# A change to a kernel

A Trainium2 kernel in raw Bass. Each change is traced through the code before it is run; then its result is given, and at the end why.

## The inputs

The reference program's inputs, by name, type and shape:

~~~text
x: float32 [8, 256, 256]
ctx_1024: float32 [8, 256, 256]
g_xattn: float32 [2]
g_ffn: float32 [2]
L0_ffn_gate_w: float32 [32, 256]
L0_ffn_gate_bias: float32 [32]
L0_ffn_w_gate: float32 [32, 128, 256]
L0_ffn_w_up: float32 [32, 128, 256]
L0_ffn_w_down: float32 [32, 256, 128]
L0_ffn_sh_gate: float32 [256, 256]
L0_ffn_sh_up: float32 [256, 256]
L0_ffn_sh_down: float32 [256, 256]
L1_xattn_Wq: float32 [256, 256]
L1_xattn_bq: float32 [256]
L1_xattn_Wk: float32 [256, 256]
L1_xattn_bk: float32 [256]
L1_xattn_Wv: float32 [256, 256]
L1_xattn_bv: float32 [256]
L1_xattn_Wo: float32 [256, 256]
L1_xattn_bo: float32 [256]
L1_ffn_gate_w: float32 [2, 256]
L1_ffn_w1: float32 [2, 256, 1024]
L1_ffn_b1: float32 [2, 1024]
L1_ffn_w2: float32 [2, 1024, 256]
L1_ffn_b2: float32 [2, 256]
L1_ffn_sw1: float32 [256, 1024]
L1_ffn_sb1: float32 [1024]
L1_ffn_sw2: float32 [1024, 256]
L1_ffn_sb2: float32 [256]
~~~

## The kernel

This version passes the check below. Parts that the changes do not touch are left out, as marked.

~~~python
from contextlib import ExitStack
import concourse.bass as bass
from concourse import mybir
F32 = mybir.dt.float32
F16 = mybir.dt.float16
BF16 = mybir.dt.bfloat16
I32 = mybir.dt.int32
ALU = mybir.AluOpType
ACT = mybir.ActivationFunctionType
AX = mybir.AxisListType
ds = bass.ds
P = 128
B, S, D = 8, 256, 256
TOK = B * S
NT = TOK // P
KC = D // P
CH = 512
NC = TOK // CH
CT = CH // P
E, INNER, GROUPS, TOP_GROUPS, TOP_K = 32, 128, 8, 4, 8
# ... lines 21 to 23 left out
EW = 3 * D
HEADS, DH, WINDOW = 16, 16, 64
SPAN = P + WINDOW
HIDDEN, SOURCES = 1024, 3
BLOCKS = SOURCES * HIDDEN // P
UB = HIDDEN // P
# ... lines 30 to 32 left out
LAST = FIRST + STEPS2 * UB
# ... lines 34 to 40 stand in the diff
WS = 64.0
# ... lines 42 to 44 left out
NEG = -1e30
# ... lines 46 to 52 left out
R_G, R_BIAS = 0, 4
R_BV = R_BIAS + E
R_BO = R_BV + D
R_B2 = R_BO + D
ROWS = R_B2 + SOURCES * D
# ... lines 58 to 63 left out
        self.engine, self.sem, self.at = engine, sem, 0
    def inc(self, ins):
        ins.then_inc(self.sem, 1)
        self.at = self.at + 1
        return ins
    def wait(self):
        self.engine.wait_ge(self.sem, self.at)
def since(engine, sem, count):
    if not isinstance(count, int) or count > 0:
        engine.wait_ge(sem, count)
def flat(t):
    return t[:, :, :].rearrange("p a n -> p (a n)")
def one(a):
    return a.rearrange("p a n -> p (a n)")
def two_layers(nc, x, ctx_in, ctxT_in, wexp, wrest, rows_in, cols_in, out):
    st = ExitStack()
    with st:
        def sb(name, shape, dt=F32):
            return st.enter_context(nc.sbuf_tensor(name, shape, dt))
        def sem(name):
            return st.enter_context(nc.semaphore(name))
# ... lines 85 to 89 left out
        X = sb("X", [P, NT, D])
        TM = sb("TM", [P, NT, D])
        rows = sb("rows", [P, ROWS])
# ... lines 93 to 95 left out
        ident = sb("ident", [P, D])
        identb = sb("identb", [P, P], BF16)
        decs = sb("decs", [P, 2, D])
# ... lines 99 to 101 left out
        mean = sb("mean", [P, NT])
        veps = sb("veps", [P, NT])
        rstd = sb("rstd", [P, NT])
# ... lines 105 to 108 left out
        shift = sb("shift", [P, NT])
# ... lines 110 to 113 left out
        wr_hi, wr_lo = big[:, 0:REST], big[:, REST:2 * REST]
# ... lines 115 to 121 left out
        ew_hi = sb("ew_hi", [P, 2, EW], F16)
        ew_lo = sb("ew_lo", [P, 2, EW], F16)
        pc_raw = sb("pc_raw", [P, PW])
        act_s = sb("act_s", [P, 2, CH])
        prod = sb("prod", [P, 2, CH])
        H_hi = sb("H_hi", [P, 4, CH], F16)
# ... lines 128 to 135 left out
        maskb = sb("maskb", [P, 2, 2 * SPAN], BF16)
        headsel = sb("headsel", [P, HEADS, P], BF16)
        slot4 = sb("slot4", [P, 4])
        waiter = sb("waiter", [P, 1])
        slotm = sb("slotm", [P, 1])
        bq4 = sb("bq4", [P, 4])
        bkc = sb("bkc", [P, 4])
        qa = sb("qa", [P, 3, 4 * S], F16)
        tgb = sb("tgb", [P, 2, D])
        nm = sb("nm", [P, 2, HEADS])
        LOW_ROWS = 32
        nmT = sb("nmT", [P, 2 * P], BF16)
        rc = sb("rc", [P, 2, HEADS // 2])
# ... lines 149 to 172 left out
        tile_no, before, ones16 = wide[:, 0:8 * TILES], wide[:, 8 * TILES:8 * TILES + P], \
# ... lines 174 to 209 left out
        rows_st = flat(H_hi)[:, 1024:2048].bitcast(F32).rearrange("p (h d) -> p h d", h=2)
# ... lines 211 to 213 left out
        piece_room = ([pc_raw[:, :], one(ew_raw[:, :, :])[:, 0:PW]] * 2
                      + [one(ew_raw[:, :, :])[:, 0:PW]] + [flat(TM)[:, n * PW:n * PW + PW] for n in range(3)]
                      + ([one(ew_raw[:, :, :])[:, 0:PW]] + [flat(TM)[:, n * PW:n * PW + PW] for n in range(3)]) * 2)
        def room_sem(n):
            return n % 2 if n < 4 else 2 + n % 4
# ... lines 219 to 240 stand in the diff
        A_V = A_K + KC * QD
        A_O = A_V + KC * D
        ps = st.enter_context(nc.psum_tensor("ps", [P, 8, 512], F32))
# ... lines 244 to 253 left out
        shift_ready, odd_rows_ready = sem("shift_ready"), sem("odd_rows_ready")
# ... lines 255 to 263 left out
        turns = [Turn(f"turn{n}") for n in range(3)]
# ... lines 265 to 268 left out
        pc_hi_done, pc_split = sem("pc_hi_done"), sem("pc_split")
# ... lines 270 to 285 left out
        ctx_hi_done, ctx_split = sem("ctx_hi_done"), sem("ctx_split")
# ... lines 287 to 299 stand in the diff
        d_done, y_added = sem("d_done"), sem("y_added")
# ... lines 301 to 320 left out
        def at_step(table, b, n):
            return table.get((b, n)) if isinstance(b, int) else None
# ... lines 323 to 330 stand in the diff
            return n if n < 2 else 5 + (n - 2) % 3
        def later(i):
            return not isinstance(i, int) or i > 0
# ... lines 334 to 343 left out
        def within(b):
            return not isinstance(b, int) or b < B
        block = st.enter_context(nc.Block())
        @block.sync
        def _(sp):
# ... lines 349 to 378 left out
            sp.wait_ge(weights_ready, 1)
            sp.dma_start(ctx_raw, ctxT_in).then_inc(ctxT_loaded, 16)
# ... lines 381 to 386 left out
# ... lines 387 to 404 stand in the diff
                             H2[:, n, :, :]).then_inc(h_stored, 16)
            for n in range(B):
                if n == B - 2:
                    sp.wait_ge(y_added, 1)
                    sp.dma_start(x3_rows[:, 0:CT, :], X[:, 0:CT, :]).then_inc(x3_stored, 16)
                store_rows2(n)
            for c in range(1, NC):
                sp.wait_ge(y_added, c + 1)
                sp.dma_start(x3_rows[:, CT * c:CT * c + CT, :], X[:, CT * c:CT * c + CT, :]).then_inc(x3_stored, 16)
        @block.gpsimd
        def _(pool):
# ... lines 416 to 418 left out
            nc.gpsimd.affine_select(out=ident[:, 0:P], in_=ident[:, 0:P], pattern=[[-1, P]], base=0,
                                    channel_multiplier=1, compare_op=ALU.not_equal, fill=1.0).then_inc(ident_ready, 1)
            nc.gpsimd.memset(halfs[:, :], -0.5)
            pool.wait_ge(ident_ready, 1)
            nc.gpsimd.tensor_copy(identb[:, :], ident[:, 0:P]).then_inc(consts_ready, 1)
            def inverse_root(n, a=0, z=NT):
                pool.wait_ge(veps_ready, n)
# ... lines 426 to 432 stand in the diff
                step.inc(nc.gpsimd.affine_select(out=v, in_=v, pattern=[[0, 2], [-1, SPAN]],
                                                 base=WINDOW * (1 + qt), channel_multiplier=1,
                                                 compare_op=ALU.is_ge, fill=NEG))
                step.wait()
                step.inc(nc.gpsimd.affine_select(out=v, in_=v, pattern=[[0, 2], [1, SPAN]],
                                                 base=WINDOW * (1 - qt), channel_multiplier=-1,
# ... lines 439 to 445 left out
            def add_mixed(b):
                pool.wait_ge(mix_scaled, b + 1)
                xb = X[:, 2 * b:2 * b + 2, :]
                nc.gpsimd.tensor_tensor(xb, xb, TM[:, 2 * b:2 * b + 2, :], ALU.add).then_inc(x_mixed, 1)
            inverse_root(1, 0, HALF)
            for b in range(B):
# ... lines 452 to 455 left out
# ... lines 456 to 470 stand in the diff
                                        H16[:, 2 * n:2 * n + 2, 0:D], ALU.subtract).then_inc(rows_lo_done, 1)
            def set_lo(m):
                hi, lo = set_home(m)
                pool.wait_ge(raw_hi_done, m + 1)
                nc.gpsimd.tensor_tensor(lo, raw[m % RAWS], hi, ALU.subtract).then_inc(raw_split[m % RAWS], 1)
# ... lines 476 to 539 left out
            def keys_lo(b, par):
                pool.wait_ge(kh_done, b + 1)
# ... lines 542 to 548 stand in the diff
                xb = X[:, 2 * b:2 * b + 2, :]
                nc.gpsimd.tensor_tensor(xb, xb, tgb[:, 0, :].unsqueeze(1).broadcast_to([P, 2, D]), ALU.add)\
                    .then_inc(bias_added, 1)
            def rows2_lo(n):
                pool.wait_ge(r2_hi_done, n + 1)
                t, at = rows_home(n)
                nc.gpsimd.tensor_tensor(H2[:, n, :, D:2 * D], t[:, 2 * at:2 * at + 2, :],
                                        H2[:, n, :, 0:D], ALU.subtract).then_inc(r2_lo_done, 1)
            def attend(b, par):
# ... lines 558 to 570 left out
# ... lines 571 to 578 stand in the diff
# ... lines 579 to 668 left out
        def _(act):
# ... lines 670 to 788 left out
            def query(b):
# ... lines 790 to 796 left out
                nc.scalar.activation(qh, tq, ACT.Copy).then_inc(qh_done, 1)
            def key(b, par):
                act.wait_ge(k_done, b + 1)
                since(act, k_ready, b)
                for g in range(4):
                    last = nc.scalar.activation(tk[:, g * D:g * D + D],
                                                ps[:, 2 + g // 2, (g % 2) * D:(g % 2) * D + D],
                                                ACT.Identity, bias=bkc[:, g:g + 1], scale=1.0 / WS)
# ... lines 805 to 814 stand in the diff
                nc.scalar.activation(H2[:, n, :, 0:D], t[:, 2 * at:2 * at + 2, :], ACT.Copy)\
# ... lines 816 to 822 stand in the diff
                    act.wait_ge(sT_done, 8 * b + n + 1)
                    since(act, p_split, 8 * b + n - 3)
# ... lines 825 to 832 stand in the diff
                        turn_hi(turns[2], k, EARLY_BANK[k])
                if within(b + 2):
                    query_turn_hi(b + 2, par)
                probabilities_hi(b, 7)
# ... lines 837 to 842 stand in the diff
                    .then_inc(turns[1].hi_done, 1)
            act.wait_ge(bias_rows, 1)
# ... lines 845 to 859 stand in the diff
# ... lines 860 to 863 left out
            def relu(n):
# ... lines 865 to 870 left out
                else:
                    k, u = (n - FIRST) // UB, n % UB
                    act.wait_ge(route_step, BIASES)
                    nc.scalar.activation(act_s[:, n % 2, 0:SU], ps[:, n % 2, 0:SU], ACT.Relu,
                                         bias=bias2[:, k, u:u + 1], scale=1.0 / WS).then_inc(relu_done, 1)
            def turn2_hi(k):
                act.wait_ge(turns[2].turned, B + k + 1)
                since(act, h_done, FIRST + UB * (k - 1))
                nc.scalar.activation(gT2[:, k % 2, 0:KC, :], ps[:, 3, :].rearrange("p (k n) -> p k n", k=KC), ACT.Copy)\
# ... lines 880 to 887 stand in the diff
# ... lines 888 to 890 left out
        def _(dve):
# ... lines 892 to 1257 left out
            for n in range(2):
                dve.wait_ge(ctx_hi_done, n + 1)
                w = slice(n * TOK, n * TOK + TOK)
                nc.vector.tensor_tensor(one(uT_lo)[:, w], ctx_raw[:, w], one(uT_hi)[:, w], ALU.subtract)\
# ... lines 1262 to 1294 stand in the diff
                dve.wait_ge(bias_added, b + 1)
                xb = flat(X[:, ds(2 * b, 2), :])
                nc.vector.scalar_tensor_tensor(xb, ps[:, output_bank(b), :], tgw[:, 1:2], xb, ALU.mult, ALU.add)\
                    .then_inc(x_added, 1)
            def batch_stats(b):
                dve.wait_ge(x_added, b + 1)
# ... lines 1301 to 1331 stand in the diff
                for k in range(4 * (g % 2), 4 * (g % 2) + 4):
                    done = 16 * b + (g // 2) * TOP_K + k
                    since(dve, z_added, done)
                    xt = one(X[:, t, :])
                    nc.vector.scalar_tensor_tensor(xt, Z[:, (g // 2) * TOP_K + k, :], weight_of[:, t, k], xt,
                                                   ALU.mult, ALU.add).then_inc(z_added, 1)
            def query_moments(b):
                dve.wait_ge(z_added, 16 * b + 16)
                tile_stats(2 * b)
# ... lines 1341 to 1354 stand in the diff
                                        aT[:, par, 0, :, :], ALU.subtract).then_inc(turns[1].lo_done, 1)
            def attend(b, par):
# ... lines 1357 to 1376 stand in the diff
                        else:
# ... lines 1378 to 1383 left out
                    if k is not None:
# ... lines 1385 to 1403 stand in the diff
                                               ALU.mult, ALU.add).then_inc(floor_added, 1)
            STEPS = 9
            for g in range(4):
# ... lines 1407 to 1418 stand in the diff
                    add_rows(1, 2 + n)
                if n == 2:
                    query_moments(1)
# ... lines 1422 to 1435 stand in the diff
                for par in (1, 0):
                    step.at = base + 2 * STEPS * i + STEPS * (1 - par)
# ... lines 1438 to 1546 left out
            def turn2_lo(k):
                dve.wait_ge(turns[2].turned, B + k + 1)
                since(dve, h_done, FIRST + UB * (k - 1))
                nc.vector.tensor_copy(gT2[:, k % 2, KC:2 * KC, :], ps[:, 2, :].rearrange("p (k n) -> p k n", k=KC))\
                    .then_inc(turns[2].lo_done, 1)
# ... lines 1552 to 1557 left out
# ... lines 1558 to 1564 stand in the diff
# ... lines 1565 to 1601 left out
        def _(pe):
# ... lines 1603 to 1800 left out
            def by_group(t):
                return t.rearrange("p (g n) -> p g n", g=4)
            def score_rows(b, par, n):
                qt, gp, jp = n // 4, (n // 2) % 2, n % 2
                if n == 0:
                    pe.wait_ge(q_ready, b + 1)
                    pe.wait_ge(kh_done, b + 1)
# ... lines 1808 to 1822 stand in the diff
            def score_columns(b, par, n):
                g, jp = n // 2, n % 2
                if n == 0 and within(b + 1):
                    pe.wait_ge(tq_done, b + 2)
# ... lines 1827 to 1878 stand in the diff
                    pe.wait_ge(v_ready, B)
                    pe.wait_ge(x_added, b)
# ... lines 1881 to 1891 stand in the diff
                pe.wait_ge(pc_split, PIECES)
# ... lines 1893 to 1937 left out
            def hidden(n, at):
# ... lines 1939 to 1947 left out
                else:
                    q = (n - FIRST) // UB
                    pe.wait_ge(turns[2].hi_done, B + q + 1)
                    pe.wait_ge(turns[2].lo_done, B + q + 1)
# ... lines 1952 to 1955 left out
            def second(n, at):
                pe.wait_ge(h_split, n + 1)
                u = n % UB
                if n < FIRST:
# ... lines 1960 to 1968 stand in the diff
                    tiles, bank, w_hi, w_lo = CT, 4 + 2 * (c % 2), wr_hi[:, w], wr_lo[:, w]
# ... lines 1970 to 1975 left out
                for t in range(tiles):
                    c4 = slice(t * P, t * P + P)
                    last = three(ps[:, bank + t // 2, (t % 2) * D:(t % 2) * D + D], H_hi[:, n % 4, c4],
                                 H_lo[:, n % 4, c4], w_hi, w_lo, u == 0 and t % 2 == 0, u == UB - 1,
                                 skip_group_check=True)
                last.then_inc(d_done, 1)
            def first_hidden():
                pe.wait_ge(exp_done, 8 * B)
# ... lines 1984 to 2040 stand in the diff
            query_turn(0)
# ... lines 2042 to 2058 left out
            for n in range(LAST):
# ... lines 2060 to 2062 left out
                    hidden(n + 2, at)
# ... lines 2064 to 2070 stand in the diff
                    pe.wait_ge(gd_ready, 1)
                    pe.wait_ge(x_added, B)
                    pe.wait_ge(turns[2].lo_done, B - 2)
                    for k in range(B - 2):
                        gates(k)
                if n == HIGH_GATES:
                    pe.wait_ge(turns[2].lo_done, B)
# ... lines 2078 to 2082 left out
                    lists2()
# ... lines 2084 to 2091 stand in the diff
    import numpy as np
    c = np.ascontiguousarray
    def halves(w):
        return w.reshape(KC, P, -1).transpose(1, 0, 2).reshape(P, -1)
# ... lines 2096 to 2110 left out
    for w1, w2 in zip(firsts, seconds):
        for n in range(HIDDEN // P):
# ... lines 2113 to 2119 stand in the diff
    b1 = np.concatenate([a["L1_ffn_sb1"], a["L1_ffn_b1"].reshape(-1)]).reshape(BLOCKS, P).T
    cols = c(np.concatenate([a["L1_xattn_bq"][twice].reshape(4, P).T, a["L1_xattn_bk"][twice].reshape(4, P).T, b1,
# ... lines 2122 to 2134 left out
~~~

## The check

Each version is built for the chip and then run in the instruction-level simulator with its race detector on. The run must end, and the outputs must be finite and agree with the reference within bounds. A version can fail by a data race, a semaphore race, a deadlock, NaN or inf, wrong values, a read of memory that it has not written, or a refusal by the build. The simulator fills memory that was never written with NaN and refuses most reads of bytes that still belong to an earlier tile. The race detector takes semaphore waits and drains, with what follows from them, as order. Queue order serves between TensorE's matmuls and transposes, except in the row-tile case below; on another engine it does not order a compute instruction's write after an earlier compute instruction's read, whatever the distance. It also counts as data races, when nothing orders them, two engines on one PSUM bank and 32-partition quadrant, reads included; two matmuls from different row tiles of one tiling mode into one bank and quadrant; and two Pool instructions in which different Q7 cores both read or both write the same 16 partitions, the cores being counted from each operand's start partition. A wait on an engine's compute instruction covers its earlier compute instructions. Most reads of SBUF or PSUM bytes last written under another tensor's name are refused, padding included.

## Change 1, to the kernel above

~~~diff
--- before.py
+++ after.py
@@ -34,7 +34,8 @@
 ECOLS = UB * 2 * D
 QD = 2 * D
 W1_COLS = BLOCKS * 2 * D
-ATT_COLS = KC * (QD + QD + D + D)
+GRP = HEADS // 4
+ATT_COLS = KC * (QD + QD + D) + GRP * D
 REST = W1_COLS + ATT_COLS
 PIECES = 16
 PW = REST // PIECES
@@ -219,22 +220,22 @@
         def room_use(n):
             return n // 2 + 1 if n < 4 else n // 4
         PT = flat(TM)[:, 0:8 * 2 * SPAN].rearrange("p (n h q) -> p n h q", n=4, h=2)
-        HV = DH + 1
-        avs = flat(TM)[:, 8 * 2 * SPAN:8 * 2 * SPAN + HEADS * HV].rearrange("p (a h d) -> p a h d", a=2, h=8)
+        rB = flat(TM)[:, 8 * 2 * SPAN:8 * 2 * SPAN + CH]
         tq = sT_hi[:, 0, :].bitcast(F32)
         tk = sT_hi[:, 1, :].bitcast(F32)
         P_hi = one(sT_lo)[:, 0:8 * 2 * SPAN].rearrange("p (n h q) -> p n h q", n=4, h=2)
         qh = one(sT_lo)[:, 8 * 2 * SPAN:8 * 2 * SPAN + 1024]
         P_lo = flat(ew_raw).bitcast(F16).rearrange("p (n h q) -> p n h q", n=4, h=2)
-        qs = flat(H_hi)[:, 0:1024]
-        alone = [qa[:, n, :] for n in range(3)] + [pc_raw[:, 0:2 * S].bitcast(F16)]
+        qs = [flat(H_hi)[:, 0:1024], qa[:, 0, :]]
         kh = [flat(H_lo)[:, n * 1024:n * 1024 + 1024] for n in range(2)]
         kl = [flat(stage).bitcast(F16)[:, n * 1024:n * 1024 + 1024] for n in range(2)]
-        V2 = [flat(t)[:, 0:2 * HEADS * 2 * HV].rearrange("p (n d) -> p n d", d=2 * HV) for t in (ew_hi, ew_lo)]
+        V2 = [flat(t)[:, 0:2 * HEADS * 2 * DH].rearrange("p (n d) -> p n d", d=2 * DH) for t in (ew_hi, ew_lo)]
+        nm_parts = pc_raw[:, 0:P].bitcast(BF16).rearrange("p (t j r) -> p t j r", t=2, j=4)
+        ones32 = pc_raw[:, P:P + 16].bitcast(F16)
+        nm_sel = headsel[:, 0:GRP, :]
         vt = prod[:, 1, :]
-        cT = prod[:, 0, :].bitcast(F16).rearrange("p (s k n) -> p s k n", s=2, k=KC)
-        cT_hi, cT_lo = cT[:, 0, :, :], cT[:, 1, :, :]
-        cx = decs
+        cT_hi, cT_lo = (qa[:, n, :].rearrange("p (g n) -> p g n", g=GRP) for n in (1, 2))
+        cx = [flat(decs), prod[:, 0, :]]
         ctx_raw = flat(TM)
         A_Q = W1_COLS
         A_K = A_Q + KC * QD
@@ -287,13 +288,13 @@
         bias_rows, bias_added, bias2_added = sem("bias_rows"), sem("bias_added"), sem("bias2_added")
         q_done, k_done, v_done = sem("q_done"), sem("k_done"), sem("v_done")
         tq_done, tk_done, qh_done, kh_done = sem("tq_done"), sem("tk_done"), sem("qh_done"), sem("kh_done")
-        alone_zero, alone_loaded, v_hi_done = sem("alone_zero"), sem("alone_loaded"), sem("v_hi_done")
+        v_out, v_hi_done = sem("v_out"), sem("v_hi_done")
         q_ready, k_ready, v_ready = sem("q_ready"), sem("k_ready"), sem("v_ready")
         rows_done, max_done = sem("rows_done"), sem("max_done")
         nm_turned, nm_hi_done, nm_ready = sem("nm_turned"), sem("nm_hi_done"), sem("nm_ready")
         sT_done, exp_done = sem("sT_done"), sem("exp_done")
-        p_hi_done, p_split, av_done, av_read = sem("p_hi_done"), sem("p_split"), sem("av_done"), sem("av_read")
-        cx_ready, cx_turned, c_hi_done, c_split = sem("cx_ready"), sem("cx_turned"), sem("c_hi_done"), sem("c_split")
+        p_hi_done, p_split, av_done = sem("p_hi_done"), sem("p_split"), sem("av_done")
+        cx_ready, c_hi_done, c_split = sem("cx_ready"), sem("c_hi_done"), sem("c_split")
         o_done, x_added = sem("o_done"), sem("x_added")
         gd_ready, gate_step, route_step = sem("gd_ready"), sem("gate_step"), sem("route_step")
         h_done, relu_done, h_split = sem("h_done"), sem("relu_done"), sem("h_split")
@@ -323,8 +324,6 @@
         HALF = NT // 2
         EARLY = 4
         FFN_EARLY = 12
-        def context_bank(b):
-            return 5 if within(b + 1) else 3
         def output_bank(b):
             return 4 if within(b + 1) else 2
         def turn_bank(n):
@@ -387,18 +386,8 @@
             sp.wait_ge(ctx_split, 2)
             for n in range(5, 12):
                 load_piece(n, n - 3 if n >= 8 else 0)
-            def set_apart(b):
-                sp.wait_ge(q_ready, b + 1)
-                since(sp, exp_done, 8 * b)
-                for j in range(4):
-                    sl = slice(32 * j, 32 * j + 32)
-                    sp.dma_start(alone[j][sl, :], qs[sl, :]).then_inc(alone_loaded, 16)
-            sp.wait_ge(alone_zero, 1)
-            set_apart(0)
             for n in range(12, PIECES):
                 load_piece(n, n - 3)
-            for b in range(1, B):
-                set_apart(b)
             def store_rows2(n):
                 sp.wait_ge(r2_lo_done, n + 1)
                 sp.dma_start(h2_rows.rearrange("(p t) n -> p t n", t=NT)[:, 2 * n:2 * n + 2, :],
@@ -426,7 +415,6 @@
                 nc.gpsimd.tensor_tensor(rstd[:, a:z], veps[:, a:z], halfs[:, a:z], ALU.pow).then_inc(rstd_ready, 1)
             step.inc(nc.gpsimd.memset(maskb[:, :, :], 0.0))
             step.inc(nc.gpsimd.memset(slot4[:, :], 1.0))
-            nc.gpsimd.memset(nmT[:, :], 0.0)
             step.wait()
             for qt in range(2):
                 v = maskb[:, qt, :].rearrange("p (h q) -> p h q", h=2)
@@ -456,15 +444,13 @@
                 add_mixed(b)
             inverse_root(4, HALF, NT)
             def head_selector():
-                step.inc(nc.gpsimd.memset(headsel[:, :, :], 0.0))
-                step.wait()
-                for base in (0, -LOW_ROWS):
-                    step.inc(nc.gpsimd.affine_select(out=headsel[:, :, :], in_=headsel[:, :, :],
-                                                     pattern=[[-1, HEADS], [0, P]], base=base, channel_multiplier=1,
-                                                     compare_op=ALU.not_equal, fill=1.0))
-                    step.wait()
-                for t in alone[:3]:
-                    step.inc(nc.gpsimd.memset(t, 0.0))
+                step.inc(nc.gpsimd.memset(nm_sel, 0.0))
+                step.wait()
+                for row in range(0, P, GRP):
+                    if row % 32 < 2 * GRP:
+                        step.inc(nc.gpsimd.affine_select(out=nm_sel, in_=nm_sel, pattern=[[-1, GRP], [0, P]], base=-row,
+                                                         channel_multiplier=1, compare_op=ALU.not_equal, fill=1.0))
+                        step.wait()
             def rows_lo(n):
                 pool.wait_ge(rows_hi_done, n + 1)
                 nc.gpsimd.tensor_tensor(H16[:, 2 * n:2 * n + 2, D:2 * D], R[:, 2 * n:2 * n + 2, :],
@@ -542,7 +528,7 @@
                 nc.gpsimd.tensor_tensor(kl[par], tk, kh[par], ALU.subtract).then_inc(k_ready, 1)
             def values_lo(b, par):
                 pool.wait_ge(v_hi_done, b + 1)
-                nc.gpsimd.tensor_tensor(V2[par][:, :, HV:HV + DH], vt.rearrange("p (n d) -> p n d", d=DH),
+                nc.gpsimd.tensor_tensor(V2[par][:, :, DH:2 * DH], vt.rearrange("p (n d) -> p n d", d=DH),
                                         V2[par][:, :, 0:DH], ALU.subtract).then_inc(v_ready, 1)
             def add_bias(b):
                 pool.wait_ge(turns[1].rows_ready, b + 1)
@@ -571,8 +557,6 @@
                 if b + 2 < B:
                     keys_lo(b + 2, par)
                     values_lo(b + 2, par)
-            pool.wait_ge(pc_split, 3)
-            nc.gpsimd.memset(alone[3], 0.0).then_inc(alone_zero, 1)
             fetch(1, 0)
             inverse_root(5, 0, 2)
             for g in range(1, 4):
@@ -805,10 +789,24 @@
                 last.then_inc(tk_done, 1)
                 act.wait_ge(tk_done, b + 1)
                 nc.scalar.activation(kh[par], tk, ACT.Copy).then_inc(kh_done, 1)
-            def context_hi(b):
-                act.wait_ge(cx_turned, b + 1)
-                nc.scalar.activation(cT_hi, ps[:, context_bank(b), :].rearrange("p (k n) -> p k n", k=KC), ACT.Copy)\
-                    .then_inc(c_hi_done, 1)
+            def context_hi(b, half):
+                act.wait_ge(cx_ready, 2 * b + half + 1)
+                since(act, o_done, b)
+                nc.scalar.activation(cT_hi[:, 2 * half:2 * half + 2, :], cx[half].rearrange("p (g n) -> p g n", g=2),
+                                     ACT.Copy).then_inc(c_hi_done, 1)
+            def values_hi(b, par):
+                act.wait_ge(v_out, b + 1)
+                since(act, av_done, GRP * b - GRP)
+                nc.scalar.activation(V2[par][:, :, 0:DH], vt.rearrange("p (n d) -> p n d", d=DH), ACT.Copy)\
+                    .then_inc(v_hi_done, 1)
+            def query_rows(b):
+                act.wait_ge(shift_ready, b + 3)
+                since(act, turns[1].turned, b)
+                for h in range(2):
+                    c = ds(2 * b + h, 1)
+                    last = nc.scalar.activation(rows_st[:, h, :], one(X[:, c, :]), ACT.Identity, bias=shift[:, c],
+                                                scale=rstd[:, c])
+                last.then_inc(turns[1].rows_ready, 1)
             def rows2_hi(n):
                 act.wait_ge(turns[2].rows_ready, n + 1)
                 t, at = rows_home(n)
@@ -816,7 +814,7 @@
                     .then_inc(r2_hi_done, 1)
             def probabilities_hi(b, n):
                 act.wait_ge(exp_done, 8 * b + n + 1)
-                since(act, av_done, 8 * b + n - 3)
+                since(act, av_done, GRP * b + (n - 4) // 2 + 1)
                 nc.scalar.activation(P_hi[:, n % 4, :, :], PT[:, n % 4, :, :], ACT.Copy).then_inc(p_hi_done, 1)
             def attend(b, par):
                 for n in range(8):
@@ -825,8 +823,12 @@
                     nc.scalar.activation(PT[:, n % 4, :, :], ps[:, 0:2, 0:2 * SPAN], ACT.Exp).then_inc(exp_done, 1)
                     if n >= 1:
                         probabilities_hi(b, n - 1)
-                    if n == 2 and later(b):
-                        context_hi(b - 1)
+                    if n == 1 and later(b):
+                        context_hi(b - 1, 1)
+                    if n == 5 and within(b + 2):
+                        query_rows(b + 2)
+                    if n == 7:
+                        context_hi(b, 0)
                     k = at_step(EARLY_EVICT, b, n)
                     if k is not None:
                         rows2_hi(k)
@@ -837,6 +839,7 @@
                 if within(b + 2):
                     query(b + 2)
                     key(b + 2, par)
+                    values_hi(b + 2, par)
             def query_turn_hi(b, par):
                 act.wait_ge(turns[1].turned, b + 1)
                 nc.scalar.activation(aT[:, par, 0, :, :], ps[:, 5, :].rearrange("p (k n) -> p k n", k=KC), ACT.Copy)\
@@ -845,15 +848,19 @@
             key(0, 0)
             for n in range(4, 8):
                 piece_hi(n)
+            values_hi(0, 0)
+            query_rows(0)
             query_turn_hi(0, 0)
             query(0)
             for n in range(8, 12):
                 piece_hi(n)
+            query_rows(1)
             query_turn_hi(1, 1)
             for n in range(12, PIECES):
                 piece_hi(n)
             query(1)
             key(1, 1)
+            values_hi(1, 1)
             act.wait_ge(pc_split, PIECES)
             attend(0, 0)
             with act.Fori(0, LOOPED // 2) as i:
@@ -880,8 +887,8 @@
                     .then_inc(turns[2].hi_done, 1)
             for n in range(LAST):
                 relu(n)
-                if n == 1:
-                    context_hi(B - 1)
+                if n == 0:
+                    context_hi(B - 1, 1)
                 if n in EVICT_AT:
                     rows2_hi(EVICT_AT[n])
                     turn_hi(turns[2], EVICT_AT[n], 3)
@@ -1262,33 +1269,32 @@
                     .then_inc(ctx_split, 1)
             piece_lo(2)
             piece_lo(3)
-            for par in range(2):
-                nc.vector.memset(V2[par][:, :, DH], 1.0)
-                last = nc.vector.memset(V2[par][:, :, DH + HV], 0.0)
+            dve.wait_ge(pc_split, 3)
+            nc.vector.memset(one(nm_parts.rearrange("p t j r -> p t (j r)")), 0.0)
+            last = nc.vector.memset(ones32, 1.0)
             step.inc(last)
             step.wait()
-            def split_queries(b):
+            def split_queries(b, par):
                 dve.wait_ge(qh_done, b + 1)
-                since(dve, alone_loaded, 64 * b)
-                nc.vector.scalar_tensor_tensor(qs, qh, slotm[:, 0:1], tq, ALU.mult, ALU.add).then_inc(q_ready, 1)
-            def split_values(b, par):
+                since(dve, sT_done, 8 * b - 8)
+                nc.vector.scalar_tensor_tensor(qs[par], qh, slotm[:, 0:1], tq, ALU.mult, ALU.add).then_inc(q_ready, 1)
+            def values_out(b):
                 dve.wait_ge(v_done, b + 1)
-                step.inc(nc.vector.scalar_tensor_tensor(
+                since(dve, v_ready, b)
+                nc.vector.scalar_tensor_tensor(
                     vt.rearrange("p (k n) -> p k n", k=2), ps[:, 4, :].rearrange("p (k n) -> p k n", k=2), 1.0 / WS,
-                    rows[:, R_BV:R_BV + D].unsqueeze(1).broadcast_to([P, 2, D]), ALU.mult, ALU.add))
-                step.wait()
-                vh = vt.rearrange("p (n d) -> p n d", d=DH)
-                nc.vector.tensor_copy(V2[par][:, :, 0:DH], vh).then_inc(v_hi_done, 1)
+                    rows[:, R_BV:R_BV + D].unsqueeze(1).broadcast_to([P, 2, D]), ALU.mult, ALU.add).then_inc(v_out, 1)
             def maxima(b, n):
                 qt, gp, jp = n // 4, (n // 2) % 2, n % 2
                 dve.wait_ge(rows_done, 8 * b + n + 1)
                 a = 2
-                o = nm[:, qt, gp * 8 + jp * 4:gp * 8 + jp * 4 + 4].rearrange("p (j g) -> p j g", j=2)
+                o = nm[:, qt, :].rearrange("p (j g) -> p j g", j=4)[:, 2 * jp:2 * jp + 2, 2 * gp:2 * gp + 2]
                 nc.vector.tensor_reduce(o, ps[:, a:a + 2, 0:2 * SPAN].rearrange("p a (g q) -> p a g q", g=2),
                                         AX.X, ALU.max, negate=True).then_inc(max_done, 1)
-            def context_lo(b):
-                dve.wait_ge(c_hi_done, b + 1)
-                nc.vector.tensor_tensor(cT_lo, ps[:, context_bank(b), :].rearrange("p (k n) -> p k n", k=KC), cT_hi,
+            def context_lo(b, half):
+                dve.wait_ge(c_hi_done, 2 * b + half + 1)
+                g = slice(2 * half, 2 * half + 2)
+                nc.vector.tensor_tensor(cT_lo[:, g, :], cx[half].rearrange("p (g n) -> p g n", g=2), cT_hi[:, g, :],
                                         ALU.subtract).then_inc(c_split, 1)
             def add_attention(b):
                 dve.wait_ge(o_done, b + 1)
@@ -1301,31 +1307,27 @@
                 tile_stats(2 * b)
                 return tile_stats(2 * b + 1)
             def half_context(b, half):
-                dve.wait_ge(av_done, 8 * b + 4 * half + 4)
-                for qt in range(2):
-                    last = nc.vector.tensor_reduce(
-                        avs[:, qt, :, :], ps[:, 6 + qt, 0:8 * 2 * HV].rearrange("p (h s d) -> p h d s", h=8, s=2),
-                        AX.X, ALU.add)
-                last.then_inc(av_read, 1)
-                dve.wait_ge(av_read, 2 * b + half + 1)
-                step.inc(nc.vector.reciprocal(rc[:, :, :], avs[:, :, :, DH]))
-                step.wait()
-                for qt in range(2):
-                    last = nc.vector.tensor_tensor(
-                        cx[:, qt, half * P:half * P + P].rearrange("p (h d) -> p h d", h=8), avs[:, qt, :, 0:DH],
-                        rc[:, qt, :].unsqueeze(2).broadcast_to([P, 8, DH]), ALU.mult)
-                last.then_inc(cx_ready, 1)
+                dve.wait_ge(av_done, GRP * b + 2 * half + 2)
+                since(dve, c_hi_done, 2 * b - 1 + half)
+                since(dve, cx_ready, 2 * b + half)
+                step.inc(nc.vector.reciprocal(rB, ps[:, 7, :]))
+                step.wait()
+                nc.vector.tensor_tensor(cx[half], ps[:, 6, :], rB, ALU.mult).then_inc(cx_ready, 1)
             def probabilities_lo(b, n):
                 dve.wait_ge(p_hi_done, 8 * b + n + 1)
                 nc.vector.tensor_tensor(P_lo[:, n % 4, :, :], PT[:, n % 4, :, :], P_hi[:, n % 4, :, :], ALU.subtract)\
                     .then_inc(p_split, 1)
+            def part_maxima(b):
+                dve.wait_ge(max_done, 8 * b + 8)
+                since(dve, nm_turned, b)
+                of_part = nm.rearrange("p t (j g) -> p t j g", j=4)
+                step.inc(nc.vector.tensor_copy(nm_parts[:, :, :, 0:GRP], of_part))
+                step.wait()
+                nc.vector.tensor_tensor(nm_parts[:, :, :, GRP:2 * GRP], of_part, nm_parts[:, :, :, 0:GRP],
+                                        ALU.subtract).then_inc(nm_hi_done, 1)
             def turn_maxima(b):
                 dve.wait_ge(nm_turned, b + 1)
-                turned = ps[0:HEADS, 5, 0:2 * P]
-                nc.vector.tensor_copy(nmT[0:HEADS, :], turned).then_inc(nm_hi_done, 1)
-                dve.wait_ge(nm_hi_done, b + 1)
-                nc.vector.tensor_tensor(nmT[LOW_ROWS:LOW_ROWS + HEADS, :], turned, nmT[0:HEADS, :], ALU.subtract)\
-                    .then_inc(nm_ready, 1)
+                nc.vector.tensor_copy(nmT[:, :], ps[:, 5, 0:2 * P]).then_inc(nm_ready, 1)
             def add_rows(b, g):
                 t = ds(2 * b + g // 2, 1)
                 dve.wait_ge(z_moved[g], 64 * b + 64)
@@ -1341,14 +1343,11 @@
                 step.inc(tile_stats(2 * b + 1))
                 step.wait()
                 moments(2 * b, 2 * b + 2)
-            def query_rows(b):
+            def query_shift(b):
                 dve.wait_ge(rstd_ready, 5 + b)
-                since(dve, turns[1].turned, b)
-                for h in range(2):
-                    c = ds(2 * b + h, 1)
-                    last = nc.vector.tensor_scalar(rows_st[:, h, :], one(X[:, c, :]), mean[:, c], rstd[:, c],
-                                                   ALU.subtract, ALU.mult)
-                last.then_inc(turns[1].rows_ready, 1)
+                w = ds(2 * b, 2)
+                nc.vector.scalar_tensor_tensor(shift[:, w], mean[:, w], -1.0, rstd[:, w], ALU.mult, ALU.mult)\
+                    .then_inc(shift_ready, 1)
             def query_turn_lo(b, par):
                 dve.wait_ge(turns[1].hi_done, b + 1)
                 nc.vector.tensor_tensor(aT[:, par, 1, :, :], ps[:, 5, :].rearrange("p (k n) -> p k n", k=KC),
@@ -1357,20 +1356,22 @@
                 for n in range(8):
                     if n >= 2:
                         probabilities_lo(b, n - 2)
+                    if within(b + 1):
+                        maxima(b + 1, n)
+                    if n == 0 and later(b):
+                        half_context(b - 1, 1)
+                    if n == 2 and later(b):
+                        context_lo(b - 1, 1)
+                    if n < 4 and within(b + 2):
+                        add_rows(b + 2, n)
+                    if n == 4 and within(b + 2):
+                        query_moments(b + 2)
+                    if n == 5 and within(b + 2):
+                        query_shift(b + 2)
+                    if n == 5 and later(b):
+                        add_attention(b - 1)
                     if n == 7:
                         half_context(b, 0)
-                    if within(b + 1):
-                        maxima(b + 1, n)
-                    if n == 2 and later(b):
-                        context_lo(b - 1)
-                    if n < 4 and within(b + 2):
-                        add_rows(b + 2, n)
-                    if n == 4 and later(b):
-                        add_attention(b - 1)
-                    if n == 4 and within(b + 2):
-                        query_moments(b + 2)
-                    if n == 6 and within(b + 2):
-                        query_rows(b + 2)
                     if n == 0 and not within(b + 2):
                         if within(b + 1):
                             moments(0, FIRST_TILES)
@@ -1385,19 +1386,23 @@
                         turn_lo(turns[2], k, EARLY_BANK[k])
                 if within(b + 2):
                     query_turn_lo(b + 2, par)
+                if within(b + 1):
+                    part_maxima(b + 1)
                 probabilities_lo(b, 6)
                 if within(b + 1):
                     turn_maxima(b + 1)
+                context_lo(b, 0)
                 if not later(b):
                     floor_row()
                 probabilities_lo(b, 7)
                 if within(b + 2):
-                    split_queries(b + 2)
+                    split_queries(b + 2, par)
                 if later(b):
                     batch_stats(b - 1)
-                half_context(b, 1)
+                if not within(b + 1):
+                    half_context(b, 1)
                 if within(b + 2):
-                    split_values(b + 2, par)
+                    values_out(b + 2)
             def floor_row():
                 dve.wait_ge(floor_done, 1)
                 nc.vector.scalar_tensor_tensor(tgb[:, 1, :], ps[:, 4, 0:D], tgw[:, 3:4], tgb[:, 1, :],
@@ -1407,12 +1412,12 @@
                 add_rows(0, g)
                 piece_lo(4 + g)
             query_moments(0)
-            split_values(0, 0)
-            query_rows(0)
+            values_out(0)
+            query_shift(0)
             add_rows(1, 0)
             query_turn_lo(0, 0)
             add_rows(1, 1)
-            split_queries(0)
+            split_queries(0, 0)
             for n in range(8):
                 maxima(0, n)
                 if n < 2:
@@ -1422,14 +1427,15 @@
                 if n < 4:
                     piece_lo(8 + n)
                 if n == 4:
-                    query_rows(1)
+                    query_shift(1)
                 if n == 6:
                     query_turn_lo(1, 1)
+            part_maxima(0)
             turn_maxima(0)
             for n in range(12, PIECES):
                 piece_lo(n)
-            split_queries(1)
-            split_values(1, 1)
+            split_queries(1, 1)
+            values_out(1)
             attend(0, 0)
             base = step.at
             with dve.Fori(0, LOOPED // 2) as i:
@@ -1558,7 +1564,7 @@
             for n in range(LAST):
                 split(n)
                 if n == 1:
-                    context_lo(B - 1)
+                    context_lo(B - 1, 1)
                 if n == 4:
                     add_attention(B - 1)
                     step.inc(batch_stats(B - 1))
@@ -1808,15 +1814,14 @@
                 else:
                     pe.wait_ge(max_done, 8 * b + n)
                 for jj in range(2):
-                    j = 2 * jp + jj
-                    bank = 2 + jj
-                    sl = slice(32 * j, 32 * j + 32)
-                    nc.tensor.matmul(ps[:, bank, 0:2 * SPAN], identb[:, :], maskb[:, qt, :], start=True,
+                    nc.tensor.matmul(ps[:, 2 + jj, 0:2 * SPAN], identb[:, :], maskb[:, qt, :], start=True,
                                      stop=False, skip_group_check=True)
-                    for gg in range(2):
+                for gg in range(2):
+                    for jj in range(2):
+                        sl = slice(32 * (2 * jp + jj), 32 * (2 * jp + jj) + 32)
                         last = nc.tensor.matmul(
-                            ps[:, bank, gg * SPAN:gg * SPAN + SPAN],
-                            by_group(qs)[sl, 2 * gp + gg, qt * P:qt * P + P],
+                            ps[:, 2 + jj, gg * SPAN:gg * SPAN + SPAN],
+                            by_group(qs[par])[sl, 2 * gp + gg, qt * P:qt * P + P],
                             by_group(kh[par])[sl, 2 * gp + gg, qt * WINDOW:qt * WINDOW + SPAN],
                             start=False, stop=(gg == 1), skip_group_check=True)
                 last.then_inc(rows_done, 1)
@@ -1827,52 +1832,37 @@
                 else:
                     pe.wait_ge(exp_done, 8 * b + n)
                 for jj in range(2):
-                    j = 2 * jp + jj
-                    bank = jj
-                    at_h = (g // 2) * 8 + j * 2 + g % 2
-                    nc.tensor.matmul(ps[:, bank, 0:2 * SPAN].rearrange("p (t q) -> p t q", t=2), identb[:, :],
+                    nc.tensor.matmul(ps[:, jj, 0:2 * SPAN].rearrange("p (t q) -> p t q", t=2), identb[:, :],
                                      maskb[:, :, 0:SPAN], start=True, stop=False, skip_group_check=True)
-                    for kt in range(2):
-                        o = ps[:, bank, kt * SPAN:kt * SPAN + SPAN]
-                        q = by_group(alone[j])[:, g, kt * WINDOW:kt * WINDOW + SPAN]
-                        keys = slice(kt * P, kt * P + P)
-                        nc.tensor.matmul(o, headsel[:, at_h, :], nmT[:, kt * WINDOW:kt * WINDOW + SPAN],
-                                         start=False, stop=False, skip_group_check=True)
-                        nc.tensor.matmul(o, by_group(kh[par])[:, g, keys], q, start=False, stop=False,
-                                         skip_group_check=True)
-                        last = nc.tensor.matmul(o, by_group(kl[par])[:, g, keys], q, start=False, stop=True,
-                                                skip_group_check=True)
+                for kt in range(2):
+                    at = slice(kt * WINDOW, kt * WINDOW + SPAN)
+                    keys = slice(kt * P, kt * P + P)
+                    q = by_group(qs[par])[:, g, at]
+                    for k, (a, m) in enumerate(((nm_sel[:, g, :], nmT[:, at]), (by_group(kh[par])[:, g, keys], q),
+                                                (by_group(kl[par])[:, g, keys], q))):
+                        for jj in range(2):
+                            sl = slice(32 * (2 * jp + jj), 32 * (2 * jp + jj) + 32)
+                            last = nc.tensor.matmul(ps[:, jj, kt * SPAN:kt * SPAN + SPAN], a[sl], m[sl], start=False,
+                                                    stop=(k == 2), skip_group_check=True)
                 last.then_inc(sT_done, 1)
-            def values(b, par, n):
-                g, jp = n // 2, n % 2
-                pe.wait_ge(p_split, 8 * b + n + 1)
-                if n % 4 == 0:
-                    since(pe, av_read, 2 * b + n // 4)
-                for jj in range(2):
-                    h = 4 * g + 2 * jp + jj
-                    w = slice((h % 8) * 2 * HV, (h % 8 + 1) * 2 * HV)
-                    v = [V2[par][:, kt * HEADS + h, :] for kt in range(2)]
-                    for bank, full, q_full, part, q_part, rows_part in (
-                            (6, 0, slice(0, P), 1, slice(SPAN, SPAN + WINDOW), slice(WINDOW, P)),
-                            (7, 1, slice(SPAN + WINDOW, 2 * SPAN), 0, slice(P, SPAN), slice(0, WINDOW))):
-                        for first, p in ((True, P_hi), (False, P_lo)):
-                            nc.tensor.matmul(ps[:, bank, w], p[:, n % 4, jj, q_full], v[full], start=first,
-                                             stop=False, skip_group_check=True)
-                        for end, p in ((False, P_hi), (True, P_lo)):
-                            last = nc.tensor.matmul(ps[rows_part, bank, w], p[:, n % 4, jj, q_part], v[part],
-                                                    start=False, stop=end, skip_group_check=True)
+            def values(b, par, g):
+                pe.wait_ge(p_split, 8 * b + 2 * g + 2)
+                if g % 2 == 0:
+                    since(pe, cx_ready, 2 * b + g // 2)
+                for kt in range(2):
+                    at = slice((g % 2) * 2 * P + kt * WINDOW, (g % 2) * 2 * P + kt * WINDOW + SPAN)
+                    for first, part in ((True, P_hi), (False, P_lo)):
+                        for bank in (6, 7):
+                            for j in range(4):
+                                p = part[:, (2 * g + j // 2) % 4, j % 2, kt * SPAN:kt * SPAN + SPAN]
+                                v = V2[par][:, kt * HEADS + 4 * g + j, :] if bank == 6 else ones32
+                                last = nc.tensor.matmul(ps[32 * j:32 * j + 32, bank, at], v, p,
+                                                        start=(g % 2 == 0 and kt == 0 and first),
+                                                        stop=(g % 2 == 1 and kt == 1 and not first),
+                                                        skip_group_check=True)
                 last.then_inc(av_done, 1)
-            def turn_context(b):
-                pe.wait_ge(cx_ready, 2 * b + 2)
-                if isinstance(b, int) and b == B - 1:
-                    pe.wait_ge(turns[2].lo_done, 6)
-                for k in range(KC):
-                    for qt in range(2):
-                        last = nc.tensor.transpose(ps[:, context_bank(b), k * 2 * P + qt * P:k * 2 * P + qt * P + P],
-                                                   cx[:, qt, k * P:k * P + P], ident[:, 0:P])
-                last.then_inc(cx_turned, 1)
             def project_out(b):
-                pe.wait_ge(c_split, b + 1)
+                pe.wait_ge(c_split, 2 * b + 2)
                 if within(b + 2):
                     pe.wait_ge(v_ready, b + 3)
                 elif within(b + 1):
@@ -1881,11 +1871,11 @@
                 if isinstance(b, int) and b == B - 1:
                     pe.wait_ge(turns[2].lo_done, 6)
                 for qt in range(2):
-                    for k in range(KC):
+                    for k in range(GRP):
                         w = slice(A_O + k * D, A_O + k * D + D)
                         c = slice(qt * P, qt * P + P)
                         last = three(ps[:, output_bank(b), qt * D:qt * D + D], cT_hi[:, k, c], cT_lo[:, k, c], wr_hi[:, w],
-                                     wr_lo[:, w], k == 0, k == KC - 1)
+                                     wr_lo[:, w], k == 0, k == GRP - 1)
                 last.then_inc(o_done, 1)
             def floor_rows():
                 pe.wait_ge(gd_ready, 2)
@@ -1960,9 +1950,8 @@
                     c = n // UB
                     if n == 0:
                         pe.wait_ge(x_added, B - 1)
-                        pe.wait_ge(c_split, B - 1)
                     if n == UB:
-                        pe.wait_ge(av_read, 2 * B)
+                        pe.wait_ge(cx_ready, 2 * B)
                     if u == 0 and c >= 2:
                         pe.wait_ge(y_added, c - 1)
                     w = slice(u * 2 * D + D, (u + 1) * 2 * D)
@@ -1984,57 +1973,49 @@
                 hidden(0, None)
                 hidden(1, None)
             def turn_maxima(b):
-                pe.wait_ge(max_done, 8 * b + 8)
-                since(pe, c_split, b - 1)
+                pe.wait_ge(nm_hi_done, b + 1)
                 if isinstance(b, int) and b == B - 1:
                     pe.wait_ge(turns[2].lo_done, 3)
                 for qt in range(2):
-                    last = nc.tensor.transpose(ps[0:HEADS, 5, qt * P:qt * P + P], nm[:, qt, :], ident[:, 0:P])
+                    last = nc.tensor.matmul(ps[:, 5, qt * P:qt * P + P], nm_parts[:, qt, :, :].rearrange("p j r -> p (j r)"),
+                                            identb[:, :], start=True, stop=True, skip_group_check=True)
                 last.then_inc(nm_turned, 1)
             def attend(b, par):
                 pe.wait_ge(nm_ready, b + 1)
-                pe.wait_ge(alone_loaded, 64 * b + 64)
+                pe.wait_ge(q_ready, b + 1)
                 pe.wait_ge(k_ready, b + 1)
                 for n in range(8):
                     score_columns(b, par, n)
                     if within(b + 1):
                         score_rows(b + 1, 1 - par, n)
-                    if n == 1 and later(b):
-                        turn_context(b - 1)
-                    if n == 3 and later(b):
+                    if n == 4 and later(b):
                         project_out(b - 1)
                     if n == 3:
                         pe.wait_ge(v_ready, b + 1)
-                    if 3 <= n < 7:
-                        values(b, par, n - 3)
+                    if n in (3, 5, 7):
+                        values(b, par, (n - 3) // 2)
                     k = at_step(EARLY_TURN, b, n)
                     if k is not None:
                         since(pe, turns[2].lo_done, k - 1 if k in (4, 5) else k)
-                        if k == 0:
-                            pe.wait_ge(c_split, B - 2)
                         t, at = rows_home(k)
                         turn(turns[2], k, at, EARLY_BANK[k], t)
                     if n == 6 and within(b + 2):
                         query_turn(b + 2)
                     if n == 5 and not later(b):
                         floor_rows()
-                values(b, par, 4)
                 if within(b + 2):
                     pe.wait_ge(exp_done, 8 * b + 8)
                     project_queries(b + 2, par)
-                values(b, par, 5)
                 if within(b + 1):
                     turn_maxima(b + 1)
                 else:
                     first_hidden()
                 if within(b + 2):
                     project_keys(b + 2)
-                values(b, par, 6)
                 if within(b + 2):
                     project_values(b + 2)
-                values(b, par, 7)
+                values(b, par, 3)
             def query_turn(b):
-                since(pe, c_split, b - 2)
                 turn(turns[1], b, 0, 5, rows_st)
             project_keys(0)
             project_values(0)
@@ -2064,7 +2045,6 @@
                 for k in TURN_AT:
                     if n == TURN_AT[k]:
                         pe.wait_ge(turns[2].lo_done, k)
-                        pe.wait_ge(c_split, B)
                         t, at = rows_home(k)
                         turn(turns[2], k, at, 3, t)
                 if n == LOW_GATES:
@@ -2084,8 +2064,6 @@
                 if n >= FIRST - 4 and (n + 4) % UB == 0 and n + 4 < LAST:
                     turn2((n + 4 - FIRST) // UB)
                 second(n, at)
-                if n == 0:
-                    turn_context(B - 1)
                 if n == 2:
                     project_out(B - 1)
 def _layout(a):
@@ -2113,7 +2091,8 @@
             rest += [halves(w1[:, n * P:n * P + P]), w2[n * P:n * P + P]]
     twice = np.stack([np.arange(D).reshape(HEADS, DH)] * 2, 1).reshape(-1)
     rest += [halves(a["L1_xattn_Wq"].T[:, twice]), halves(a["L1_xattn_Wk"].T[:, twice]),
-             halves(a["L1_xattn_Wv"].T), halves(a["L1_xattn_Wo"].T)]
+             halves(a["L1_xattn_Wv"].T),
+             a["L1_xattn_Wo"].T[twice].reshape(GRP, P, D).transpose(1, 0, 2).reshape(P, -1)]
     wrest = c(np.concatenate(rest, 1))
     rows = c(np.concatenate([a["g_xattn"], a["g_ffn"], a["L0_ffn_gate_bias"], a["L1_xattn_bv"], a["L1_xattn_bo"],
                              a["L1_ffn_sb2"], a["L1_ffn_b2"][0], a["L1_ffn_b2"][1]]).reshape(1, -1))
~~~

### Trace

1. Hunks in order.
- Constants: GRP=4; `ATT_COLS` goes 3072 to 3584, so REST is 15872 and PW 992.
- Views: rB in TM; qs is two buffers; V2 is 32 wide; `nm_parts` and `ones32` in pc_raw; nm_sel in headsel; cT in qa[1..2]; cx in decs and prod[:,0].
- Semaphores: alone_*, av_read and cx_turned go, v_out comes.
- SP: the `alone` DMAs go. Pool: fewer memsets, a new selector.
- ACT: context_hi by halves, values_hi, query_rows moved in.
- DVE: values_out, split_queries, half_context, part_maxima, query_shift.
- PE: row-tiled scores, column-tiled values, no turn_context, a new turn_maxima, project_out over 4 chunks.
- Host: Wo doubled.

2. Do the sizes fit? REST/16 is exactly 992. Three pieces in TM end at 2976, below rB at 3072..3584 (TM has 4096). A piece in ew_raw needs 992 of 1536. nm_parts takes fp32 columns 0..127 of pc_raw, giving 256 bf16 (r=32), and ones32 takes 128..143. V2 needs 1024 of 1536. `big` is declared in left-out lines; wr_hi and wr_lo grow together by 2048 bytes if it follows REST, and pc_raw by 128. No total can be formed.

3. Do the row-tiled scores collide? The full-K mask matmul writes bank jj. Then jj=0 uses row tile 2jp into bank 0, and jj=1 row tile 2jp+1 into bank 1. Within a batch, each bank sees one 32-row tile until `pe.wait_ge(exp_done, 8 * b + n)` or the max_done wait, so there different row tiles never meet unordered in one bank.

4. Selector: rows 0,4,32,36,64,68,96,100 each put ones at p=row+g. nm_parts row 32j+g is the high part and 32j+4+g the low part, and nmT is its transpose, so K=32 slice j sums both for head 4g+j. The nm view (j g) with [2jp:2jp+2, 2gp:2gp+2] matches the reduce order. Rows r≥8 are zeroed by the memset after `dve.wait_ge(pc_split, 3)`, when piece 2, the last in pc_raw, has been split.

5. Values accumulation. For g=0, kt=0, high part, start=True clears each quadrant j of banks 6 and 7 once and writes 0..191. kt=1 writes 64..255: 64..191 add and 192..255 overwrite. g=1 starts at column 256 with clear bits and no start. By the Trainium skill's PSUM page (bits per quadrant and column) this gives the right sums. Column tiles hit different quadrants. Bank 7 with ones32 gives the denominator on all 32 rows. V2 holds 16 high then 16 low, and Wo's doubled rows add them, 4 chunks of 128.

6. P slots. n=4 waits av_done 4b+1 (g=0). n=0 waits 4b-1, g=2 of batch b-1. n=3 waits 4b. All cover slot n-4. P_lo follows p_hi_done and inherits this.

7. Can PE, ACT and DVE lock? PE at n=7 does values(b,2): p_split 8b+6 comes from DVE's n=7 opening, and cx_ready 2b+1 from half_context(b,0). The latter needs av_done 4b+2 (PE n=5) and follows maxima(b+1,7), whose rows PE issued before values. ACT hi(6) needs 4b+2, already issued. ACT context_hi(b,0) then waits on DVE n=7. PE n=4 project_out needs c_split 2b, from DVE n=2 after ACT n=1 after DVE n=0; that last needs av_done 4b from the previous body. At the end, values_hi(b+2) needs av_done 4b+4, issued after project_values, while v_out needs only v_done. No cycle.

8. DVE write after DVE read on cx. context_lo(b-1,0) reads cx[0]; half_context(b,0) rewrites it at n=7. Between them PE waits c_split 2b, o_done rises, and add_attention(b-1) waits for it at n=5. For half 1, add_attention(b-2) in the previous body does it. rB has the cx_ready wait. ACT reads of cx are covered by c_hi_done 2b-1+half.

9. cT rewrites: ACT waits o_done b, and context_lo follows through c_hi_done. nm is rewritten by maxima after turn_maxima waited nm_turned, which follows nm_hi_done. nm_parts waits nm_turned. nmT is rewritten after nm_turned, which covers PE's earlier score reads. qs[par] waits sT_done 8b-8, batch b-2 complete. vt waits v_ready b, which covers ACT's and Pool's reads.

10. DVE's `STEPS = 9` is used inside the loop. Before, a body had two half_context steps and one in split_values. Now it has half_context(b-1,1), half_context(b,0) and one in part_maxima: again three, the other six unchanged. The constant still holds.

11. Bank 5 lost its c_split waits. turn_maxima(b+1) waits nm_hi_done b+2, raised after query_turn_lo(b+2) on DVE, which followed ACT's read. query_turn(b+2) comes after PE's nm_ready wait. At the tail, second(0) needs h_split, which follows all DVE attend reads. Bank 3 no longer holds context. Banks 6,7 wait cx_ready 16, the last half_context.

12. query_rows waits `shift_ready, b + 3`, so two increments must precede batch 0. Those lines are left out, as are any later counted waits on shift_ready. Start-up: pieces 8..11 are converted before query_rows(1), and DVE needs exactly those before query_shift(1) at n=4. rows_st is guarded by turned b, and X is rewritten by Pool only after rows_ready.

13. Tail: context_hi(7,1) follows relu(0), context_lo(7,1) is at split n=1, and project_out(7) at n=2 waits c_split 16. Eight batches times two give 16. qa is now read until there; whether left-out lines reuse qa, or pc_raw, earlier is not shown.

14. Operands: tensor_tensor takes ps[:,6] plus SBUF rB, one PSUM input. PSUM writers are matmuls only. The K=32 slices start at 0/32/64/96, all allowed.

15. Weighing: no printed line gives a failure. The riskiest new access is the rewrite of cx[0] on DVE after context_lo's read, closed by `dve.wait_ge(o_done, b + 1)` in add_attention. Remaining doubt lies in unseen shift_ready counts, space and left-out aliases. The forecast is a pass.

Verdict before the run: it passes the check (chance of passing: 71 in 100).

### Result

The version passed the check. It also gave the right result on a Trainium2 chip.

## Why change 1 passed

A near version failed with a data race:

~~~text
RaceCondition: Single-core race (core 0)
WRITE(pc_raw) without proper synchronization with prior op READ(pc_raw) which is DVE instruction #656, but this WRITE is only synchronized with DVE instructions through #653.
Prior Instruction I-3907 : DVE TensorScalarPtr wait:S[pc_hi_done]>=3 out=[dt.float16@big_set+29760:[[49152, 128], [1, 992]]] in=[dt.float32@pc_raw_set:[[992, 128], [1, 992]], 64, dt.float16@big_set+13888:[[49152, 128], [1, 992]]] op0=AluOpType.mult reverse0=False op1=AluOpType.subtract reverse1=False apply_transpose=False is_tensor_scalar_addr=False is_scalar_tensor_tensor=True is_tensor_tensor_scan=False negate_second_output=False  update:S[pc_split]++1
[cut]
~~~

From that version to this one:

~~~diff
--- before.py
+++ after.py
@@ -797,4 +797,5 @@
             def values_hi(b, par):
                 act.wait_ge(v_out, b + 1)
+                since(act, av_done, GRP * b - GRP)
                 nc.scalar.activation(V2[par][:, :, 0:DH], vt.rearrange("p (n d) -> p n d", d=DH), ACT.Copy)\
                     .then_inc(v_hi_done, 1)
@@ -1269,4 +1270,5 @@
             piece_lo(2)
             piece_lo(3)
+            dve.wait_ge(pc_split, 3)
             nc.vector.memset(one(nm_parts.rearrange("p t j r -> p t (j r)")), 0.0)
             last = nc.vector.memset(ones32, 1.0)
@@ -1308,4 +1310,5 @@
                 dve.wait_ge(av_done, GRP * b + 2 * half + 2)
                 since(dve, c_hi_done, 2 * b - 1 + half)
+                since(dve, cx_ready, 2 * b + half)
                 step.inc(nc.vector.reciprocal(rB, ps[:, 7, :]))
                 step.wait()
~~~

The place most easily broken is the new use of pc_raw. `nm_parts` takes its fp32 columns 0..127 and `ones32` columns 128..143. Pieces 0 and 2 pass through the same buffer first: in `piece_room` the first four entries alternate between pc_raw and ew_raw, and no later one uses pc_raw.

DVE runs `piece_lo(2)`, `piece_lo(3)` and then the two memsets. The change puts `dve.wait_ge(pc_split, 3)` between them, so pieces 0, 1 and 2 have been split before any byte is overwritten.

The near version lacks that line. Its message names DVE #656, waiting `pc_hi_done>=3`, reading all 992 columns of `pc_raw` and raising `pc_split`: this is `piece_lo(2)`. The unsynchronized write is covered only through #653. The message does not name it; it is likely the `nm_parts` memset, the first write after those reads.

The deciding rule comes from the check and agrees with the message: on an engine other than TensorE, queue order does not order a compute instruction's write after an earlier compute instruction's read. In the kernel before the change, Pool cleared `alone[3]`, also in pc_raw, behind `pool.wait_ge(pc_split, 3)`. That wait was removed with the block, and its DVE counterpart replaces it. The version with the wait gave the right result on the chip; the near version on a chip is not run.

The trace in hindsight. Step 4 decided it: it places the memset after `dve.wait_ge(pc_split, 3)` and finds piece 2 to be the last in pc_raw, which is exactly the near version's fault. Step 15 ranked the cx[0] rewrite as riskiest; that wait also holds.

One clause of step 7 is false: `v_out` does not need only `v_done`, since `values_out(b + 2)` also waits for `v_ready` b+2. That count is raised by Pool's `values_lo(b + 1)` for the batch before, so the conclusion that there is no cycle stands. The recounts agree: PW 992, two increments of c_split for each of eight batches giving 16, and three step increments per body in step 10.

Steps 2, 10, 11, 12 and 13 rest partly on left-out lines: the space total, "the other six unchanged", the tail's h_split, the shift_ready counts, and later uses of qa and pc_raw. The pass settles these for this build and check.

To carry over. When a change lays new views over a staging buffer, find the last piece staged there and check for a wait on the completion of its last read before the first overwrite, even when read and overwrite sit on the same DVE queue. If a removed block carried such a wait for the same bytes, check that the new writer has its own.
